# A change to a kernel

A Trainium2 kernel in raw Bass. Each change is traced through the code before it is run; then its result is given, and at the end why.

## The inputs

From the reference program:

~~~python
kernel_name = 'mk_rec_standalone_d1_rec_r8_67ad18'
~~~

The reference program's inputs, by name, type and shape:

~~~text
r_coords: float32 [2048, 10, 2]
r_region_idx: int32 [2048, 10]
r_poi_idx: int32 [2048, 10]
r_car_idx: int32 [2048]
r_week_idx: int32 [2048]
r_time_idx: int32 [2048]
L0_rec_region_tbl: float32 [1250, 8]
L0_rec_poi_tbl: float32 [64, 4]
L0_rec_car_tbl: float32 [62500, 16]
L0_rec_week_tbl: float32 [7, 3]
L0_rec_time_tbl: float32 [1440, 8]
L0_rec_W_rp: float32 [12, 32]
L0_rec_b_rp: float32 [32]
L0_rec_W_co: float32 [2, 8]
L0_rec_b_co: float32 [8]
L0_rec_conv_w: float32 [3, 40, 32]
L0_rec_conv_b: float32 [32]
L0_rec_Wih0: float32 [1024, 59]
L0_rec_Whh0: float32 [1024, 256]
L0_rec_bih0: float32 [1024]
L0_rec_bhh0: float32 [1024]
L0_rec_Wih1: float32 [1024, 256]
L0_rec_Whh1: float32 [1024, 256]
L0_rec_bih1: float32 [1024]
L0_rec_bhh1: float32 [1024]
L0_rec_W1: float32 [256, 512]
L0_rec_b1: float32 [512]
L0_rec_W2: float32 [512, 1024]
L0_rec_b2: float32 [1024]
L0_rec_W3: float32 [1024, 512]
L0_rec_b3: float32 [512]
~~~

## The kernel

This version passes the check below. Parts that the changes do not touch are left out, as marked.

~~~python
from contextlib import ExitStack
import concourse.bass as bass
from concourse import mybir
F32 = mybir.dt.float32
F32R = mybir.dt.float32r
F16 = mybir.dt.float16
BF16 = mybir.dt.bfloat16
I32 = mybir.dt.int32
ALU = mybir.AluOpType
ACT = mybir.ActivationFunctionType
AX = mybir.AxisListType
P = 128
NCOL = 512
# ... lines 14 to 16 left out
DMA = 16
# ... lines 18 to 20 left out
SCALE_FROM = (127 + 14 + 127) * EXP_ONE
UNSCALE_BY = 14 * EXP_ONE
# ... lines 23 to 28 stand in the diff
    def __init__(self, layer, t, counts, bank0, before, slots=None, first=False, last=False, batch=None,
                 x_part=None):
        self.layer, self.t, self.first, self.last = layer, t, first, last
# ... lines 32 to 39 left out
        self.before = before
# ... lines 41 to 51 left out
    def tile(self, t):
        return self.tiles + (8 * t - 2 if t else 0)
# ... lines 54 to 58 left out
def make_cell(base, layer, t, bank0, before, last_t):
    x_part = {(0, 0): 0, (0, 1): 1, (0, 2): 1}.get((layer, t))
    return Cell(layer, t, base.counts(layer, t), bank0, before, first=(t == 0), last=(layer == 1 and t == last_t),
                batch=base.batch, x_part=x_part)
def opening_cells(steps):
    base = Base(0, steps, plain)
    first = make_cell(base, 0, 0, 0, None, steps - 1)
    first.opening = True
# ... lines 67 to 73 stand in the diff
    tiles = 8 * steps - 2
    def cell(base, layer, t, bank0, before):
        return "cell", make_cell(base, layer, t, bank0, before, last_t)
# ... lines 77 to 87 stand in the diff
        yield cell(base, 1, 2, bank, (0, base.tile(4)))
        with eng.Fori(0, steps - 6) as u:
# ... lines 90 to 93 left out
            yield "cell", Cell(0, t, (tile + 8, half + 2, rec + 2, half + 2), bank, (1, tile), slots=(odd, even),
                               batch=n, x_part=2)
            yield "cell", Cell(1, None, (tile, half, rec, rec + 2), bank, (0, tile + 16), slots=(even, odd))
        yield cell(base, 0, last_t - 1, bank, (1, base.tile(last_t - 2)))
# ... lines 98 to 108 left out
        before = (0, base.tiles + tiles)
        if following:
            yield "emb_gates", n + 1, 1
            after = Base(n + 1, steps, reg)
# ... lines 113 to 115 left out
            bank = (bank + 6) % 4
            before = (0, after.tile(1))
            yield "emb_gates", n + 1, 2
            yield cell(base, 1, last_t, bank, before)
            yield cell(after, 0, 1, bank, (1, base.tiles + tiles))
# ... lines 121 to 126 stand in the diff
    yield from body(nbatch - 1, False)
def build(nc, d):
    B, T, _ = d["r_coords"].shape
    REG, D_REG = d["region_tbl"].shape
    POI, D_POI = d["poi_tbl"].shape
    CAR, D_CAR = d["car_tbl"].shape
    WEEK, D_WEEK = d["week_tbl"].shape
# ... lines 134 to 136 left out
    TAPS, D_NV, D_CONV = d["conv_w"].shape
    D_FEAT = D_REG + D_POI + 2
    D_EMB = D_CAR + D_WEEK + D_TIME
    D_X = D_CONV + D_EMB
    GATES, H = d["Whh0"].shape
    HK = H // P
    M = GATES // P
    D1, D2, D3 = d["W1"].shape[1], d["W2"].shape[1], d["W3"].shape[1]
    K1, K2, O = D1 // P, D2 // P, D3 // P
    STEPS = T - TAPS + 1
    NB = B // NCOL
    GR = NCOL // P
# ... lines 149 to 154 left out
    HALF = NCOL // 2
    assert HK == 2 and M == 8 and CH == 2 and D_RP + D_CO == D_NV and D_CONV == Q and D_EMB <= Q
# ... lines 157 to 162 stand in the diff
        def sem(name):
            return ctx.enter_context(nc.semaphore(name))
# ... lines 165 to 169 left out
        coords = sb("coords", [P, NB * GR, T * 2], F32)
        feat = sb("feat", [P, GR, T, D_FEAT], F32)
        emb = sb("emb", [P, GR, 4, Q], F32)
        with ExitStack() as before_chunks:
            poi_all = sb("poi_all", [P, NCOL // SIDES, T], I32, before_chunks)
# ... lines 175 to 181 left out
        emb_tanh = sb("emb_tanh", [P, NCOL], F32)
        emb_in = sb("emb_in", [P, NCOL], F32R)
# ... lines 184 to 188 left out
        b_head = sb("b_head", [P, D3], F32)
# ... lines 190 to 192 left out
        gate_bias = sb("gate_bias", [P, 2, M], F32)
        unscale = sb("unscale", [P, 2, M], F32)
        ident = sb("ident", [P, P], F32)
        before_first = sb("before_first", [P, 1], F32)
        b3_row = sb("b3_row", [P, D3], F32)
        b12 = sb("b12", [P, K2], F32)
# ... lines 199 to 205 stand in the diff
        with ExitStack() as early:
            PAD = (WIN - TAPS) * D_FEAT
            proj_nat = sb("proj_nat", [BIAS_AT + 1, TAPS * D_NV + 1], F32, early)
            proj_t = sb("proj_t", [TAPS * D_NV, PAD + TAPS * D_FEAT + PAD], F32, early)
            proj_bias = sb("proj_bias", [TAPS * D_NV + 1, 1], F32, early)
            conv_w = sb("conv_w", [TAPS * D_NV + 1, TT, D_CONV], F32, early)
# ... lines 212 to 217 stand in the diff
            poi_part = sb("poi_part", [P, 3, D_POI], BF16, early)
            poi_block = sb("poi_block", [P, SIDES, 3, D_POI], BF16, early)
            poi_number = sb("poi_number", [P, 2], F32, early)
            week_tbl = sb("week_tbl", [P, WEEK, D_WEEK], F32, early)
# ... lines 222 to 247 left out
        with ExitStack() as before_head:
            w3 = sb("w3", [P, K2, D3], F32, before_head)
        h_last = sb("h_last", [P, 2, HK, NCOL], F32R)
        y = sb("y", [P, GR, D3], F32)
        acc = ctx.enter_context(nc.psum_tensor("acc", [P, 4, NCOL], F32))
        aux = ctx.enter_context(nc.psum_tensor("aux", [P, 4, NCOL], F32))
        first_idx_in, small_idx_in, later_idx_in = sem("first_idx_in"), sem("small_idx_in"), sem("later_idx_in")
        coords_in, later_coords_in = sem("coords_in"), sem("later_coords_in")
# ... lines 256 to 266 stand in the diff
                                                           sem("block_zeroed"))
        small_zeroed, small_step, small_ready = sem("small_zeroed"), sem("small_step"), sem("small_ready")
# ... lines 269 to 274 left out
        poi_part_step, poi_part_put, poi_block_put = sem("poi_part_step"), sem("poi_part_put"), sem("poi_block_put")
# ... lines 276 to 282 stand in the diff
        wx_acc, wx_hi_put, wx_lo_put = sem("wx_acc"), sem("wx_hi_put"), sem("wx_lo_put")
        emb_copied = sem("emb_copied")
        proj_turned, proj_put = sem("proj_turned"), sem("proj_put")
        band_acc, band_put = sem("band_acc"), sem("band_put")
        conv_bias_acc, conv_bias_put = sem("conv_bias_acc"), sem("conv_bias_put")
        w1_turned, w1_put = sem("w1_turned"), sem("w1_put")
        w12_acc, w12_put = sem("w12_acc"), sem("w12_put")
        head_acc, head_hi_put, head_low_put = sem("head_acc"), sem("head_hi_put"), sem("head_low_put")
# ... lines 291 to 296 stand in the diff
        emb_gates_acc, emb_gates_put = sem("emb_gates_acc"), sem("emb_gates_put")
        conv_acc = sem("conv_acc")
        relu_done, neg_done, tanh_done = sem("relu_done"), sem("neg_done"), sem("tanh_done")
# ... lines 300 to 304 left out
        gate_acc, gate_act = both("gate_acc"), both("gate_act")
# ... lines 306 to 311 left out
        OPENING_TILES = 6
        OWN_STEPS = (WIN, T - WIN)
        tables = {"region": d["region_tbl"], "poi": d["poi_tbl"], "car": d["car_tbl"], "time": d["time_tbl"]}
        EMB_PARTS = [[(j, g, i) for i, g in enumerate((GATE_I, GATE_G, GATE_O))] for j in range(HK)]
        EMB_PARTS.append([(j, GATE_F, 2 * j) for j in range(HK)])
# ... lines 317 to 323 stand in the diff
            return ((n * 3 + HALVES_DMAS) * DMA, (n * 3 * (TT - 1) + PAIR * HALVES_DMAS) * DMA,
                    (n + 1) * (3 * TT * DMA))[part]
        def is_first(n):
            return isinstance(n, int) and n == 0
# ... lines 328 to 347 left out
        def _(sp):
            def load(out, src, loaded):
                sp.dma_start(out, src, allow_slow_non_contiguous=True).then_inc(loaded, DMA)
# ... lines 351 to 356 left out
            load(w1_nat[:, :, :], d["W1"].rearrange("(a p) n -> p a n", p=P), w1_in)
            w2_rows = d["W2"].rearrange("(k p) n -> p k n", p=P)
# ... lines 359 to 380 stand in the diff
            load(coords[:, GR:NB * GR, :], coord_rows[:, GR:NB * GR, :], later_coords_in)
# ... lines 382 to 405 left out
        def _(pool):
# ... lines 407 to 433 left out
            for n in range(NB):
# ... lines 435 to 444 left out
                def gather_steps(begin, end, poi, landed):
                    for t in range(begin, end):
                        for g in range(GR):
                            gather("region", feat[:, g, t, 0:D_REG], idx["region"][:, n * GR + g, t:t + 1], landed)
                            if poi:
                                gather("poi", feat[:, g, t, D_REG:D_REG + D_POI],
                                       idx["poi"][:, n * GR + g, t:t + 1], landed)
                def copy_coords():
                    nc.gpsimd.tensor_copy(feat[:, :, :, D_REG + D_POI:D_FEAT],
                                          coords[:, n * GR:(n + 1) * GR, :].rearrange("p g (t c) -> p g t c", c=2)
                                          ).then_inc(coords_put, 1)
# ... lines 456 to 461 left out
                def copy_emb():
# ... lines 463 to 467 left out
                    pool.wait_ge(emb_rows_in, (n + 1) * (2 * GR * DMA))
                    nc.gpsimd.tensor_copy(emb[:, :, 1:4, :],
                                          emb[:, :, 0, :].unsqueeze(2).to_broadcast([P, GR, 3, Q])
                                          ).then_inc(emb_copied, 1)
# ... lines 472 to 485 stand in the diff
                        gather_steps(t, t + 1, False, landed)
                        pool.wait_ge(landed, (t - (PAIR_WIN if t < WIN else WIN) + 1) * GR * DMA)
# ... lines 488 to 506 left out
        def _(act):
            def load(out, src, loaded):
                act.dma_start(out, src, allow_slow_non_contiguous=True).then_inc(loaded, DMA)
# ... lines 510 to 523 left out
            load(conv_w[TAPS * D_NV:TAPS * D_NV + 1, :, :], d["conv_b"].rearrange("(a s o) -> a s o", a=1, s=1)
# ... lines 525 to 531 stand in the diff
                nc.scalar.copy(proj_t[:, PAD:PAD + TAPS * D_FEAT], aux[0:TAPS * D_NV, 1, 0:TAPS * D_FEAT]
                               ).then_inc(proj_put, 1)
                nc.scalar.copy(proj_bias[:, :], aux[0:TAPS * D_NV + 1, 1, BIAS_AT:BIAS_AT + 1]).then_inc(proj_put, 1)
# ... lines 535 to 539 left out
            def put_w12(m):
                bank = acc[:, (m + 2) % 4, :]
                act.wait_ge(w12_acc, m + 1)
                nc.scalar.copy(w12_t[:, m, :], bank[:, 0:H + 1]).then_inc(w12_put, 1)
            def put_wh_hi(i, begin=0, end=len(QUARTERS)):
                for a in range(begin, end):
                    k, q = QUARTERS[a]
                    act.wait_ge(wh_acc, 4 * i + a + 1)
                    nc.scalar.copy(wh[:, i, HI, k, q * NCOL:(q + 1) * NCOL], aux[:, WH_BANKS[i][a], :]
                                   ).then_inc(wh_hi_put, 1)
# ... lines 550 to 555 left out
            def put_head_hi(a):
                act.wait_ge(head_acc, a + 1)
                nc.scalar.copy(w_head[:, HI, a, :], acc[:, 2 + a, :]).then_inc(head_hi_put, 1)
            def put_turned(out, source, ready, count, put):
                act.wait_ge(ready, count)
                nc.scalar.copy(out, source).then_inc(put, 1)
            def elu_parts(chunk, cols):
                act.wait_ge(conv_acc, chunk + 1)
                if is_first(chunk):
                    act.wait_ge(conv_bias_put, 2)
                else:
                    act.wait_ge(conv_lo_put, chunk)
                nc.scalar.activation(neg_part[:, cols], aux[:, 3, cols], ACT.Relu,
                                     bias=conv_bias_neg[:, 0:1], scale=-1.0).then_inc(neg_done, 1)
                nc.scalar.activation(relu_part[:, cols], aux[:, 3, cols], ACT.Relu,
                                     bias=conv_bias[:, 0:1]).then_inc(relu_done, 1)
# ... lines 572 to 574 left out
            def emb_tanhs(n, source):
                act.wait_ge(emb_turned, n + 1)
# ... lines 577 to 582 stand in the diff
                    nc.scalar.copy(emb_gates[:, g * HK + j, :], aux[:, bank, :]).then_inc(emb_gates_put, 1)
            def cell_acts(s):
                layer = s.layer
                for j in range(HK):
                    if layer == 1:
                        act.wait_ge(h_done[1], ahead + s.half + j - 1)
                    for g in s.gates:
# ... lines 590 to 593 left out
                        else:
                            act.wait_ge(gate_acc[layer], count)
                            source = acc[:, s.bank(j, g), :]
                        m = g * HK + j
                        nc.scalar.activation(gates[layer][:, j, g, :], source,
                                             ACT.Tanh if g == GATE_G else ACT.Sigmoid,
                                             bias=gate_bias[:, layer, m:m + 1],
                                             scale=unscale[:, layer, m:m + 1]).then_inc(gate_act[layer], 1)
# ... lines 602 to 604 left out
            for b in range(2):
# ... lines 606 to 619 stand in the diff
            put_wh_hi(0, 3, 4)
# ... lines 621 to 638 stand in the diff
                    n, c = stage[1:]
# ... lines 640 to 649 left out
        def _(dve):
# ... lines 651 to 655 left out
            nc.vector.memset(one_col[:, :], 1.0).then_inc(one_ready, 1)
# ... lines 657 to 683 left out
            def week_lookup():
                rows = [P, NB * GR, D_WEEK, WEEK]
                dve.wait_ge(small_put, 1)
                dve.wait_ge(week_number_ready, 1)
                nc.vector.tensor_tensor(week_hot[:, :, :], small_idx[:, DAY_AT:DAY_AT + NB * GR].unsqueeze(2)
                                        .to_broadcast([P, NB * GR, WEEK]),
                                        week_number[:, :].unsqueeze(1).to_broadcast([P, NB * GR, WEEK]),
                                        ALU.is_equal).then_inc(week_step, 1)
                dve.wait_ge(week_step, 1)
                dve.wait_ge(week_tbl_in, DMA)
                nc.vector.tensor_tensor(week_part[:, :, :, :], week_hot[:, :, :].unsqueeze(2).to_broadcast(rows),
                                        week_tbl[:, :, :].rearrange("p w d -> p d w").unsqueeze(1).to_broadcast(rows),
                                        ALU.mult).then_inc(week_step, 1)
                dve.wait_ge(week_step, 2)
                nc.vector.tensor_reduce(week_rows[:, :, :], week_part[:, :, :, :], AX.X, ALU.add
                                        ).then_inc(week_put, 1)
            def row_maxima(i):
                dve.wait_ge(w_in[i], DMA)
                nc.vector.tensor_reduce(row_max[:, i, :], w_nat[i][:, :, :], AX.X, ALU.max,
                                        apply_absolute_value=True).then_inc(row_max_done, 1)
# ... lines 704 to 727 left out
            def put_wh_lo(i, begin=0, end=len(QUARTERS)):
                for a in range(begin, end):
                    k, q = QUARTERS[a]
                    cols = slice(q * NCOL, (q + 1) * NCOL)
                    dve.wait_ge(wh_hi_put, 4 * i + a + 1)
                    nc.vector.tensor_tensor(wh[:, i, LO, k, cols], aux[:, WH_BANKS[i][a], :], wh[:, i, HI, k, cols],
                                            ALU.subtract).then_inc(wh_lo_put, 1)
            def put_wx_lo():
                for b in range(4):
                    out, rows = (wx, 3 * Q) if b < 2 else (we, 4 * Q)
                    cols = slice(b % 2 * NCOL, (b % 2 + 1) * NCOL)
                    dve.wait_ge(wx_hi_put, b + 1)
                    nc.vector.tensor_tensor(out[2 * Q:rows, cols], aux[2 * Q:rows, WX_BANKS[b], :],
                                            out[2 * Q:rows, cols].bitcast(F32), ALU.subtract).then_inc(wx_lo_put, 1)
            def put_band():
                dve.wait_ge(band_acc, 1)
                nc.vector.tensor_copy(conv_band[:, :], aux[0:KF, 0, 0:P]).then_inc(band_put, 1)
            def put_conv_bias():
                dve.wait_ge(conv_bias_acc, 1)
                nc.vector.tensor_copy(conv_bias[:, :], aux[:, 1, P:P + 1]).then_inc(conv_bias_put, 1)
# ... lines 748 to 764 stand in the diff
            def put_head_lo(a):
                dve.wait_ge(head_hi_put, a + 1)
# ... lines 767 to 773 stand in the diff
                nc.vector.tensor_scalar(poi_hot[:, 1, :, :], poi_all[:, :, :], float(-POI), poi_number[:, 1:2],
                                        ALU.max, ALU.is_equal).then_inc(poi_step, 1)
                dve.wait_ge(poi_step, 2)
                nc.vector.tensor_tensor(poi_hot[:, 0, :, :], poi_hot[:, 0, :, :], poi_hot[:, 1, :, :], ALU.add
                                        ).then_inc(poi_hot_put, 1)
            def poi_parts():
                dve.wait_ge(poi_tbl_in, SIDES * DMA)
                rest = poi_tbl
                for k in range(3):
                    nc.vector.tensor_copy(poi_part[:, k, :], rest[:, :] if k == 0 else poi_rest[:, k - 1, :]
                                          ).then_inc(poi_part_put, 1)
                    if k < 2:
                        dve.wait_ge(poi_part_put, k + 1)
                        nc.vector.tensor_tensor(poi_rest[:, k, :], rest[:, :] if k == 0 else poi_rest[:, k - 1, :],
                                                poi_part[:, k, :], ALU.subtract).then_inc(poi_part_step, 1)
                        dve.wait_ge(poi_part_step, k + 1)
                dve.wait_ge(block_zeroed, 1)
                dve.wait_ge(poi_part_put, 3)
                for side in range(SIDES):
                    rows = slice(side * POI, (side + 1) * POI)
                    nc.vector.tensor_copy(poi_block[rows, side, :, :], poi_part[rows, :, :]).then_inc(poi_block_put, 1)
            def put_poi():
# ... lines 796 to 803 left out
                for side in range(SIDES):
                    nc.vector.tensor_tensor(feat[:, side * groups:(side + 1) * groups, :, D_REG:D_REG + D_POI],
                                            poi_sum[:, :, side, :].rearrange("p (g t) f -> p g t f", g=groups),
                                            rows[:, :, side, 0, :].rearrange("p (g t) f -> p g t f", g=groups),
                                            ALU.add).then_inc(poi_put, 1)
            def elu(chunk, cols, out, free):
# ... lines 810 to 813 left out
                nc.vector.reciprocal(neg_part[:, cols], neg_part[:, cols]).then_inc(elu_step, 1)
                dve.wait_ge(elu_step, chunk * 4 + 2)
                nc.vector.scalar_tensor_tensor(neg_part[:, cols], tanh_part[:, cols], 2.0, neg_part[:, cols],
                                               ALU.mult, ALU.mult).then_inc(elu_step, 1)
                dve.wait_ge(elu_step, chunk * 4 + 3)
                dve.wait_ge(relu_done, chunk + 1)
# ... lines 820 to 825 left out
                nc.vector.tensor_copy(conv_hi[:, c, to], relu_part[:, cols]).then_inc(conv_hi_put, 1)
                dve.wait_ge(conv_hi_put, chunk + 1)
                nc.vector.tensor_tensor(conv_lo[:, c, to], relu_part[:, cols], conv_hi[:, c, to].bitcast(F32),
# ... lines 829 to 835 stand in the diff
                    nc.vector.tensor_tensor(emb_in[rows, :], emb_tanh[rows, :], emb_in[rows, :].bitcast(F32),
                                            ALU.subtract).then_inc(emb_ready, 1)
            def add_embeddings(s, j, g):
                dve.wait_ge(gate_acc[0], s.tile + s.place(j, g) + 1)
                nc.vector.tensor_tensor(gates[0][:, j, g, :], acc[:, s.bank(j, g), :], emb_gates[:, g * HK + j, :],
                                        ALU.add).then_inc(gate_sum, 1)
            def sums(s, j):
                dve.wait_ge(emb_gates_put, s.batch * M + EMB_BEFORE[j + 1])
                for g in s.gates:
                    add_embeddings(s, j, g)
            def update_c(s, layer, j):
# ... lines 847 to 849 left out
                if layer == 0 and not s.first:
                    if s.opens_f:
                        dve.wait_ge(emb_gates_put, (s.batch + 1) * M)
                    for g in s.gates[0:-1]:
                        add_embeddings(s, j, g)
                dve.wait_ge(gate_act[layer], tile + 2)
# ... lines 856 to 888 left out
            def cell(s):
# ... lines 890 to 906 left out
                else:
# ... lines 908 to 910 left out
                    if not s.leaves:
# ... lines 912 to 954 stand in the diff
                    split_emb(stage[1])
# ... lines 956 to 972 left out
        def _(pe):
            def product_w12(m):
                pe.wait_ge(w2_in[m // 4], DMA)
                if m == 1:
                    pe.wait_ge(small_put, 1)
                if m >= 4:
                    pe.wait_ge(w12_put, m - 3)
                for k in range(K1):
                    mm = nc.tensor.matmul(acc[:, (m + 2) % 4, 0:H + 1], w2[:, k, m * P:(m + 1) * P], w1_t[:, k, :],
                                          start=(k == 0), stop=(k == K1 - 1))
                mm.then_inc(w12_acc, 1)
            def turn_wh(i, free, begin=0):
                layer = 0 if i == 0 else 1
                if begin == 0:
                    pe.wait_ge(w_in[i], DMA)
                    pe.wait_ge(diag_ready[layer], (1, M)[layer])
                for a, ready in enumerate(free, begin):
                    k, q = QUARTERS[a]
                    pe.wait_ge(*ready)
                    for b in range(4):
                        m = 4 * q + b
                        mm = nc.tensor.matmul(aux[:, WH_BANKS[i][a], b * P:(b + 1) * P],
                                              w_nat[i][:, m, k * P:(k + 1) * P], diag[layer][:, m, :],
                                              start=True, stop=True)
                    mm.then_inc(wh_acc, 1)
            def turn_wx(free):
                pe.wait_ge(wx_copied, 3)
                pe.wait_ge(diag_ready[0], 1)
                for b in range(4):
                    first_copy, copies = (0, 3) if b < 2 else (3, 4)
                    pe.wait_ge(*free[b])
                    for i in range(4):
                        m = b % 2 * 4 + i
                        mm = nc.tensor.matmul(aux[0:copies * Q, WX_BANKS[b], i * P:(i + 1) * P],
                                              wx_rep[:, m, first_copy:first_copy + copies, :]
                                              .rearrange("p c k -> p (c k)"), diag[0][:, m, :],
                                              start=True, stop=True)
                    mm.then_inc(wx_acc, 1)
# ... lines 1011 to 1014 left out
            def turn_proj():
                rows, cols = BIAS_AT + 1, TAPS * D_NV + 1
# ... lines 1017 to 1022 stand in the diff
                for s in range(TT):
# ... lines 1024 to 1029 left out
            def poi_rows():
                pe.wait_ge(poi_block_put, SIDES)
# ... lines 1032 to 1037 left out
                                              poi_block[:, :, :, :].rearrange("k s q f -> k (s q f)"),
                                              start=True, stop=True)
# ... lines 1040 to 1046 stand in the diff
                mm.then_inc(head_acc, 1)
# ... lines 1048 to 1055 stand in the diff
                    mm = nc.tensor.transpose(out[0:steps * D_FEAT, g * P:(g + 1) * P],
                                             feat[:, g, begin:begin + steps, :].rearrange("p t f -> p (t f)"),
# ... lines 1058 to 1075 left out
            def cell(s):
# ... lines 1077 to 1082 left out
                for j in range(HK):
                    for g in s.gates:
                        m = g * HK + j
                        rows = slice(m * P, (m + 1) * P)
                        bank = acc[:, s.bank(j, g), :]
                        place = s.place(j, g)
                        opens = place == 0
# ... lines 1090 to 1106 stand in the diff
                        if layer == 0:
                            mm = nc.tensor.matmul(bank, wx[:, rows], x_in[:, s.t, :], start=True,
# ... lines 1109 to 1131 left out
            pe.wait_ge(w1_in, DMA)
            for k in range(K1):
                for a in range(HK):
                    mm = nc.tensor.transpose(acc[:, k // 2, (k % 2 * HK + a) * P:(k % 2 * HK + a + 1) * P],
# ... lines 1136 to 1154 stand in the diff
            pe.wait_ge(first_turned_put, 1)
# ... lines 1156 to 1189 stand in the diff
                    pe.wait_ge(emb_copied, n + 1)
                    turn_emb(aux[:, 2, :])
                elif kind == "emb_gates":
# ... lines 1193 to 1196 left out
                    else:
                        pe.wait_ge(emb_gates_put, n * M + EMB_BEFORE[part])
# ... lines 1199 to 1235 left out
~~~

## The check

Each version is built for the chip and then run in the instruction-level simulator with its race detector on. The run must end, and the outputs must be finite and agree with the reference within bounds. A version can fail by a data race, a semaphore race, a deadlock, NaN or inf, wrong values, a read of memory that it has not written, or a refusal by the build. The simulator fills memory that was never written with NaN and refuses most reads of bytes that still belong to an earlier tile.

## Change 1, to the kernel above

~~~diff
--- before.py
+++ after.py
@@ -23,6 +23,7 @@
 PAIR = 2
 PAIR_WIN = 4
 SIDES = 2
+POI_PIECES = 4
 CAR_AT, TIME_AT, DAY_AT, SMALL = 0, 32, 64, 96
 BIAS_AT = 64
 class Cell:
@@ -67,7 +68,12 @@
     second = make_cell(base, 0, 1, 6 % 4, (0, base.tile(1)), steps - 1)
     second.x_part = None
     second.follows_opening = True
-    return first, second
+    return (first, second) + early_cells(base, steps - 1)
+def early_cells(base, last_t):
+    bank = 14 % 4
+    return (make_cell(base, 1, 0, bank, (0, base.tile(2)), last_t),
+            make_cell(base, 0, 2, (bank + 6) % 4, (1, base.tile(1)), last_t),
+            make_cell(base, 1, 1, (bank + 6) % 4, (0, base.tile(3)), last_t))
 def stages(eng, nbatch, steps):
     snap = eng.snap
     last_t = steps - 1
@@ -77,11 +83,7 @@
     def body(n, following):
         reg = plain if isinstance(n, int) else snap
         base = Base(n, steps, reg)
-        bank = 14 % 4
-        yield cell(base, 1, 0, bank, (0, base.tile(2)))
-        bank = (bank + 6) % 4
-        yield cell(base, 0, 2, bank, (1, base.tile(1)))
-        yield cell(base, 1, 1, bank, (0, base.tile(3)))
+        bank = (14 + 6) % 4
         yield "turn", n, 1
         yield cell(base, 0, 3, bank, (1, base.tile(2)))
         yield "conv", n, 1
@@ -121,6 +123,9 @@
         else:
             yield cell(base, 1, last_t, bank, (1, base.tile(last_t)))
         yield "head", n
+        if following:
+            for early in early_cells(after, last_t):
+                yield "cell", early
     assert tiles * 2 % 4 == 0 and steps > 6
     with eng.Fori(0, nbatch - 1) as n:
         yield from body(n, True)
@@ -157,6 +162,7 @@
     assert POI & (POI - 1) == 0 and TT == 2 * PAIR and PAIR_WIN == PAIR + TAPS - 1
     assert SIDES * POI == P
     assert K1 == 4 and K2 == 8 and O == 4
+    BIASES = 4 * M + K2
     with ExitStack() as ctx:
         def sb(name, shape, dt, stack=ctx):
             return stack.enter_context(nc.sbuf_tensor(name, shape, dt))
@@ -199,7 +205,6 @@
         head_sum = sb("head_sum", [P, D3], F32)
         one_col = sb("one_col", [P, 1], F32)
         b2_col = sb("b2_col", [P, K2], F32)
-        bias_in = sb("bias_in", [P, 2, 2, M], F32)
         row_max = sb("row_max", [P, 3, M], F32)
         exp_bits = sb("exp_bits", [P, 2, M], I32)
         row_scale = sb("row_scale", [P, 2, M], F32)
@@ -212,6 +217,7 @@
             small_raw = sb("small_raw", [SMALL, P], I32, early)
             small_wrap = sb("small_wrap", [SMALL, P], F32, early)
             small_rows = sb("small_rows", [SMALL, 2], F32, early)
+            bias_nat = sb("bias_nat", [BIASES, P], F32, early)
             poi_sum = sb("poi_sum", [P, GR // SIDES * T, SIDES, D_POI], F32, early)
             poi_tbl = sb("poi_tbl", [P, D_POI], F32, early)
             poi_rest = sb("poi_rest", [P, 2, D_POI], F32, early)
@@ -256,11 +262,10 @@
         poi_all_in, poi_tbl_in = sem("poi_all_in"), sem("poi_tbl_in")
         w_in = [sem(f"w_in{i}") for i in range(3)]
         wx_in = sem("wx_in")
-        bias_loaded = sem("bias_loaded")
+        bias_loaded, bias_turned = sem("bias_loaded"), sem("bias_turned")
         proj_in, conv_w_in = sem("proj_in"), sem("conv_w_in")
         week_tbl_in, b1_in = sem("week_tbl_in"), sem("b1_in")
-        w1_in, w2_in, b2_in, w3_in, b3_in = (sem("w1_in"), [sem("w2_in0"), sem("w2_in1")], sem("b2_in"), sem("w3_in"),
-                                             sem("b3_in"))
+        w1_in, w2_in, w3_in, b3_in = sem("w1_in"), [sem("w2_in0"), sem("w2_in1")], sem("w3_in"), sem("b3_in")
         rows_first_in, rows_in = sem("rows_first_in"), [sem("rows0_in"), sem("rows1_in")]
         emb_rows_in = sem("emb_rows_in")
         zeroed, proj_zeroed, proj_t_zeroed, block_zeroed = (sem("zeroed"), sem("proj_zeroed"), sem("proj_t_zeroed"),
@@ -276,7 +281,7 @@
         poi_sum_step, poi_put = sem("poi_sum_step"), sem("poi_put")
         coords_put = sem("coords_put")
         prep, row_max_done = sem("prep"), sem("row_max_done")
-        bias_ready = sem("bias_ready")
+        bias_step, b2_put, bias_ready = sem("bias_step"), sem("b2_put"), sem("bias_ready")
         diag_ready = [sem("diag_ready0"), sem("diag_ready1")]
         wh_acc, wh_hi_put, wh_lo_put = sem("wh_acc"), sem("wh_hi_put"), sem("wh_lo_put")
         wx_copied = sem("wx_copied")
@@ -291,6 +296,7 @@
         b12_ready = sem("b12_ready")
         one_ready, head_sum_step, head_bias_acc, head_bias_put = (sem("one_ready"), sem("head_sum_step"),
                                                                   sem("head_bias_acc"), sem("head_bias_put"))
+        coords_first_put = sem("coords_first_put")
         first_turned, first_turned_put = sem("first_turned"), sem("first_turned_put")
         turned, turned_put = [sem("turned0"), sem("turned1")], [sem("turned0_put"), sem("turned1_put")]
         emb_turned, emb_act, emb_step, emb_ready = sem("emb_turned"), sem("emb_act"), sem("emb_step"), sem("emb_ready")
@@ -317,7 +323,7 @@
         EMB_BEFORE = (0, 3, 6)
         QUARTERS = [(k, q) for k in range(HK) for q in range(2)]
         WX_BANKS = (0, 1, 3, 2)
-        WH_BANKS = ((0, 1, 2, 1), (2, 1, 0, 3), (3, 1, 0, 2))
+        WH_BANKS = ((0, 1, 2, 1), (2, 0, 1, 3), (2, 0, 1, 3))
         acc_read = (gate_sum, gate_act[1])
         HALVES_DMAS = 3 * 2
         def x_count(part, n):
@@ -359,22 +365,20 @@
             for half in range(2):
                 cols = slice(half * (D2 // 2), (half + 1) * (D2 // 2))
                 load(w2[:, :, cols], w2_rows[:, :, cols], w2_in[half])
+            load(w_nat[0][:, :, :], d["Whh0"].rearrange("(m p) k -> p m k", p=P), w_in[0])
             poi_rows_of = d["r_poi_idx"][0:NCOL, :].rearrange("(s b) t -> s (b t)", s=SIDES)
+            piece = NCOL // SIDES * T // POI_PIECES
             for side in range(SIDES):
-                load(poi_all[side * POI:(side + 1) * POI, :, :].rearrange("k b t -> k (b t)"),
-                     poi_rows_of[side:side + 1, :].partition_broadcast(POI)[:, 0, :], poi_all_in)
-            load(w_nat[0][:, :, :], d["Whh0"].rearrange("(m p) k -> p m k", p=P), w_in[0])
+                for i in range(POI_PIECES):
+                    cols = slice(i * piece, (i + 1) * piece)
+                    load(poi_all[side * POI:(side + 1) * POI, :, :].rearrange("k b t -> k (b t)")[:, cols],
+                         poi_rows_of[side:side + 1, cols].partition_broadcast(POI)[:, 0, :], poi_all_in)
             load(wx_nat[:, :, 0:D_X], d["Wih0"].rearrange("(m p) k -> p m k", p=P), wx_in)
             coord_rows = d["r_coords"].rearrange("(g p) t c -> p g (t c)", p=P)
             load(coords[:, 0:GR, :], coord_rows[:, 0:GR, :], coords_in)
-            load(week_tbl[:, :, :].rearrange("p w d -> p (w d)"),
-                 d["week_tbl"].rearrange("(a w) d -> a (w d)", a=1).partition_broadcast(P)[:, 0, :], week_tbl_in)
-            load(w3[:, :, :], d["W3"].rearrange("(k p) n -> p k n", p=P), w3_in)
-            for layer in range(2):
-                for i, k in enumerate(("bih", "bhh")):
-                    load(bias_in[:, layer, i, :], d[f"{k}{layer}"].rearrange("(m p) -> p m", p=P), bias_loaded)
             for i, k in ((1, "Wih1"), (2, "Whh1")):
                 load(w_nat[i][:, :, :], d[k].rearrange("(m p) k -> p m k", p=P), w_in[i])
+            load(w3[:, :, :], d["W3"].rearrange("(k p) n -> p k n", p=P), w3_in)
             load(b3_row[:, :], d["b3"].rearrange("(a n) -> a n", a=1).partition_broadcast(P)[:, 0, :], b3_in)
             load(idx_raw["region"][:, GR:NB * GR, :], rows_of("r_region_idx", GR, NB * GR), later_idx_in)
             load(idx_raw["poi"][:, GR:NB * GR, :], rows_of("r_poi_idx", GR, NB * GR), later_idx_in)
@@ -472,14 +476,13 @@
                 if n == 0:
                     pool.wait_ge(idx_ready, 1)
                     for t in range(PAIR_WIN):
+                        if t >= 2:
+                            pool.wait_ge(rows_first_in, (t - 1) * GR * DMA)
                         gather_steps(t, t + 1, False, rows_first_in)
-                        pool.wait_ge(rows_first_in, (t + 1) * GR * DMA)
-                    pool.wait_ge(coords_in, DMA)
-                    copy_coords()
                     pool.wait_ge(small_put, 1)
                     for g in range(0, GR, 2):
+                        pool.wait_ge(rows_first_in, (PAIR_WIN - 1 + g // 2) * GR * DMA)
                         gather_emb(g, g + 2)
-                        pool.wait_ge(emb_rows_in, (g + 2) * (2 * DMA))
                     copy_emb()
                     for t in range(PAIR_WIN, T):
                         landed = rows_in[0 if t < WIN else 1]
@@ -525,7 +528,13 @@
                  .to_broadcast([1, TT, D_CONV]), conv_w_in)
             for side in range(SIDES):
                 load(poi_tbl[side * POI:(side + 1) * POI, :], d["poi_tbl"], poi_tbl_in)
-            load(b2_col[:, :], d["b2"].rearrange("(k p) -> p k", p=P), b2_in)
+            load(week_tbl[:, :, :].rearrange("p w d -> p (w d)"),
+                 d["week_tbl"].rearrange("(a w) d -> a (w d)", a=1).partition_broadcast(P)[:, 0, :], week_tbl_in)
+            for layer in range(2):
+                for i, k in enumerate(("bih", "bhh")):
+                    row = (layer * 2 + i) * M
+                    load(bias_nat[row:row + M, :], d[f"{k}{layer}"].rearrange("(m p) -> m p", p=P), bias_loaded)
+            load(bias_nat[4 * M:BIASES, :], d["b2"].rearrange("(k p) -> k p", p=P), bias_loaded)
             def put_proj():
                 act.wait_ge(proj_turned, 1)
                 act.wait_ge(proj_t_zeroed, 1)
@@ -577,6 +586,7 @@
                 if not is_first(n):
                     act.wait_ge(emb_ready, n * 2)
                 nc.scalar.activation(emb_tanh[:, :], source, ACT.Tanh).then_inc(emb_act, 1)
+                nc.scalar.activation(emb_in[:, :], source, ACT.Tanh).then_inc(emb_step, 1)
             def put_emb_gates(n, part):
                 for i, (j, g, bank) in enumerate(EMB_PARTS[part]):
                     act.wait_ge(emb_gates_acc, n * M + EMB_BEFORE[part] + i + 1)
@@ -606,14 +616,19 @@
                 act.wait_ge(w1_turned, b + 1)
                 nc.scalar.copy(w1_t[:, 2 * b:2 * b + 2, 0:H],
                                acc[:, b, :].rearrange("p (k a) -> p k a", k=2)).then_inc(w1_put, 1)
+            for m in range(4):
+                put_w12(m)
             put_proj()
-            for m in range(K2):
+            for m in range(4, K2):
                 put_w12(m)
             act.wait_ge(wx_in, DMA)
             for k, first_col, copies, width in ((0, 0, 3, D_CONV), (3, D_CONV, 4, D_EMB)):
                 nc.scalar.copy(wx_rep[:, :, k:k + copies, 0:width],
                                wx_nat[:, :, first_col:first_col + width].unsqueeze(2)
                                .to_broadcast([P, M, copies, width])).then_inc(wx_copied, 1)
+            act.wait_ge(coords_in, DMA)
+            nc.scalar.copy(feat[:, :, :, D_REG + D_POI:D_FEAT],
+                           coords[:, 0:GR, :].rearrange("p g (t c) -> p g t c", c=2)).then_inc(coords_first_put, 1)
             put_wx_hi()
             put_wh_hi(0, 0, 3)
             put_turned(feat_t[0:KP, 0, :], aux[0:KP, 0, :], first_turned, 1, first_turned_put)
@@ -621,18 +636,19 @@
             elu_parts(0, slice(0, HALF))
             put_head_hi(0)
             diagonal1()
-            put_head_hi(1)
             emb_tanhs(0, acc[:, 0, :])
             put_wh_hi(1)
-            act.wait_ge(bias_ready, 1)
-            first, second = opening_cells(STEPS)
-            cell_acts(first)
+            put_wh_hi(2)
             for part in range(3):
                 put_emb_gates(0, part)
-            put_wh_hi(2)
+            act.wait_ge(bias_ready, 1)
+            first, *others = opening_cells(STEPS)
+            cell_acts(first)
             put_turned(feat_t[0:KP, 1, :], acc[0:KP, 0, :], turned[0], 1, turned_put[0])
+            put_head_hi(1)
             elu_parts(1, slice(0, HALF))
-            cell_acts(second)
+            for s in others:
+                cell_acts(s)
             for stage in stages(act, NB, STEPS):
                 kind = stage[0]
                 if kind == "turn":
@@ -748,17 +764,25 @@
                 dve.wait_ge(conv_bias_put, 1)
                 nc.vector.tensor_scalar(conv_bias_neg[:, :], conv_bias[:, :], -1.0, None, ALU.mult
                                         ).then_inc(conv_bias_put, 1)
+            def add_biases():
+                dve.wait_ge(bias_turned, 1)
+                bias = aux[:, 3, 0:4 * M].rearrange("p (l i m) -> p l i m", l=2, i=2)
+                nc.vector.tensor_copy(gate_bias[:, :, :], bias[:, :, 0, :]).then_inc(bias_step, 1)
+                nc.vector.tensor_copy(b2_col[:, :], aux[:, 3, 4 * M:BIASES]).then_inc(b2_put, 1)
+                dve.wait_ge(bias_step, 1)
+                nc.vector.tensor_tensor(gate_bias[:, :, :], gate_bias[:, :, :], bias[:, :, 1, :], ALU.add
+                                        ).then_inc(bias_ready, 1)
             def add_head_bias():
                 dve.wait_ge(w12_put, K2)
-                dve.wait_ge(b2_in, DMA)
+                dve.wait_ge(b2_put, 1)
                 nc.vector.tensor_tensor(b12[:, :], w12_t[:, :, H], b2_col[:, :], ALU.add).then_inc(b12_ready, 1)
-            def sum_head_bias(begin, end):
-                if begin == 0:
-                    dve.wait_ge(w3_in, DMA)
-                    dve.wait_ge(b12_ready, 1)
-                    nc.vector.tensor_scalar(head_sum[:, :], w3[:, 0, :], b12[:, 0:1], None, ALU.mult
-                                            ).then_inc(head_sum_step, 1)
-                for k in range(max(begin, 1), end):
+            def sum_head_bias():
+                dve.wait_ge(w3_in, DMA)
+                add_head_bias()
+                dve.wait_ge(b12_ready, 1)
+                nc.vector.tensor_scalar(head_sum[:, :], w3[:, 0, :], b12[:, 0:1], None, ALU.mult
+                                        ).then_inc(head_sum_step, 1)
+                for k in range(1, K2):
                     dve.wait_ge(head_sum_step, k)
                     nc.vector.scalar_tensor_tensor(head_sum[:, :], w3[:, k, :], b12[:, k:k + 1], head_sum[:, :],
                                                    ALU.mult, ALU.add).then_inc(head_sum_step, 1)
@@ -767,7 +791,7 @@
                 nc.vector.tensor_tensor(w_head[:, LO, a, :], acc[:, 2 + a, :], w_head[:, HI, a, :].bitcast(F32),
                                         ALU.subtract).then_inc(head_low_put, 1)
             def poi_one_hot():
-                dve.wait_ge(poi_all_in, SIDES * DMA)
+                dve.wait_ge(poi_all_in, SIDES * POI_PIECES * DMA)
                 dve.wait_ge(number_ready, 2 * SIDES)
                 nc.vector.tensor_scalar(poi_hot[:, 0, :, :], poi_all[:, :, :], float(POI - 1), poi_number[:, 0:1],
                                         ALU.min, ALU.is_equal).then_inc(poi_step, 1)
@@ -829,7 +853,6 @@
                                         ALU.subtract).then_inc(conv_lo_put, 1)
             def split_emb(n):
                 dve.wait_ge(emb_act, n + 1)
-                nc.vector.tensor_copy(emb_in[:, :], emb_tanh[:, :]).then_inc(emb_step, 1)
                 dve.wait_ge(emb_step, n + 1)
                 for q in (1, 3):
                     rows = slice(q * Q, (q + 1) * Q)
@@ -912,43 +935,42 @@
                         update_h(s, layer, 1)
             indices(0, "region", REG, slice(0, GR), (first_idx_in, DMA))
             small_indices()
+            week_lookup()
+            poi_parts()
+            add_biases()
+            row_maxima(0)
+            row_scales(0)
+            poi_one_hot()
             put_band()
             put_conv_bias()
-            poi_parts()
-            poi_one_hot()
-            row_maxima(0)
-            row_scales(0)
-            week_lookup()
             put_poi()
             put_wx_lo()
-            add_head_bias()
+            row_maxima(1)
             put_wh_lo(0)
-            dve.wait_ge(bias_loaded, 4 * DMA)
-            nc.vector.tensor_tensor(gate_bias[:, :, :], bias_in[:, :, 0, :], bias_in[:, :, 1, :],
-                                    ALU.add).then_inc(bias_ready, 1)
-            elu(0, slice(0, HALF), (0, slice(0, HALF)), ())
-            sum_head_bias(0, K2 // 2)
-            put_head_lo(0)
-            row_maxima(1)
             row_maxima(2)
             row_scales(1)
-            put_head_lo(1)
+            elu(0, slice(0, HALF), (0, slice(0, HALF)), ())
+            put_head_lo(0)
             split_emb(0)
             put_wh_lo(1)
-            first, second = opening_cells(STEPS)
+            put_wh_lo(2)
+            first, second, third, fourth, fifth = opening_cells(STEPS)
             cell(first)
-            sum_head_bias(K2 // 2, K2)
-            put_wh_lo(2)
+            put_head_lo(1)
             elu(1, slice(0, HALF), (0, slice(HALF, NCOL)), ())
-            dve.wait_ge(head_bias_acc, 1)
-            dve.wait_ge(b3_in, DMA)
-            nc.vector.tensor_tensor(b_head[:, :], acc[:, 1, :], b3_row[:, :], ALU.add).then_inc(head_bias_put, 1)
             cell(second)
             dve.wait_ge(x_second_put, HALVES_DMAS * DMA)
             later = slice(GR, NB * GR)
             indices(1, "region", REG, later, (later_idx_in, 2 * DMA))
+            cell(third)
+            cell(fourth)
+            sum_head_bias()
             dve.wait_ge(idx_ready, 2)
             indices(2, "poi", POI, later, (later_idx_in, 2 * DMA))
+            cell(fifth)
+            dve.wait_ge(head_bias_acc, 1)
+            dve.wait_ge(b3_in, DMA)
+            nc.vector.tensor_tensor(b_head[:, :], aux[:, 0, :], b3_row[:, :], ALU.add).then_inc(head_bias_put, 1)
             for stage in stages(dve, NB, STEPS):
                 kind = stage[0]
                 if kind == "turn_emb":
@@ -1017,6 +1039,10 @@
                 pe.wait_ge(proj_in, (2 * TAPS + 2) * DMA)
                 nc.tensor.transpose(aux[0:cols, 1, 0:rows], proj_nat[:, :], ident[0:rows, 0:rows]
                                     ).then_inc(proj_turned, 1)
+            def turn_biases():
+                pe.wait_ge(bias_loaded, 5 * DMA)
+                nc.tensor.transpose(aux[:, 3, 0:BIASES], bias_nat[:, :], ident[0:BIASES, 0:BIASES]
+                                    ).then_inc(bias_turned, 1)
             def band():
                 pe.wait_ge(proj_put, 2)
                 pe.wait_ge(conv_w_in, 2 * DMA)
@@ -1040,7 +1066,7 @@
                 mm.then_inc(poi_acc, 1)
             def product_head(a):
                 pe.wait_ge(w3_in, DMA)
-                pe.wait_ge(w12_put, K2)
+                pe.wait_ge(w12_put, K2) if a == 0 else pe.wait_ge(gate_act[0], 3 + a)
                 for k in range(K2):
                     mm = nc.tensor.matmul(acc[:, 2 + a, :], w12_t[:, k, a * P:(a + 1) * P], w3[:, k, :],
                                           start=(k == 0), stop=(k == K2 - 1))
@@ -1048,8 +1074,7 @@
             def sum_head_bias():
                 pe.wait_ge(one_ready, 1)
                 pe.wait_ge(head_sum_step, K2)
-                pe.wait_ge(gate_act[0], OPENING_TILES)
-                nc.tensor.matmul(acc[:, 1, :], one_col[:, 0:1].to_broadcast([P, P]), head_sum[:, :], start=True,
+                nc.tensor.matmul(aux[:, 0, :], one_col[:, 0:1].to_broadcast([P, P]), head_sum[:, :], start=True,
                                  stop=True).then_inc(head_bias_acc, 1)
             def turn_steps(out, begin, steps, done):
                 for g in range(GR):
@@ -1090,17 +1115,17 @@
                         if s.opening:
                             if place >= 4:
                                 pe.wait_ge(gate_act[0], place - 3)
-                            elif place >= HK:
-                                pe.wait_ge(head_low_put, place - 1)
+                            elif place == HK:
+                                pe.wait_ge(head_low_put, 1)
                         elif place >= 4:
                             pe.wait_ge(acc_read[layer], s.tile + (place - 3))
                         elif s.follows_opening:
-                            if place < HK:
-                                pe.wait_ge(gate_act[0], place + 3)
+                            if place == 1:
+                                pe.wait_ge(head_low_put, HK)
                             elif place == HK:
                                 pe.wait_ge(turned_put[0], 1)
                             else:
-                                pe.wait_ge(head_bias_put, 1)
+                                pe.wait_ge(gate_act[0], (3, None, None, OPENING_TILES)[place])
                         else:
                             before_layer, before_end = s.before
                             pe.wait_ge(acc_read[before_layer], before_end + (place - 3))
@@ -1136,19 +1161,20 @@
                                              w1_nat[:, a, k * P:(k + 1) * P], ident[:, :])
                 if k % 2 == 1:
                     mm.then_inc(w1_turned, 1)
-            turn_proj()
             pe.wait_ge(w1_put, 2)
             pe.wait_ge(b1_in, DMA)
-            product_w12(0)
-            product_w12(1)
+            for m in range(4):
+                product_w12(m)
+            turn_proj()
+            turn_biases()
+            for m in range(4, K2):
+                product_w12(m)
             band()
-            for m in range(2, K2):
-                product_w12(m)
             poi_rows()
-            turn_wx([(band_put, 1), (conv_bias_put, 1), (conv_bias_put, 1), (poi_put, SIDES)])
+            turn_wx([(band_put, 1), (conv_bias_put, 1), (bias_ready, 1), (poi_put, SIDES)])
             turn_wh(0, [(wx_lo_put, 1), (wx_lo_put, 2), (wx_lo_put, 4)])
             pe.wait_ge(rows_first_in, GR * PAIR_WIN * DMA)
-            pe.wait_ge(coords_put, 1)
+            pe.wait_ge(coords_first_put, 1)
             pe.wait_ge(wh_lo_put, 1)
             turn_steps(aux[:, 0, :], 0, PAIR_WIN, first_turned)
             turn_wh(0, [(wh_lo_put, 2)], begin=3)
@@ -1156,34 +1182,39 @@
             pe.wait_ge(wx_lo_put, 3)
             conv_pair(0)
             product_head(0)
-            product_head(1)
             pe.wait_ge(emb_copied, 1)
             turn_emb(acc[:, 0, :])
-            turn_wh(1, [(wh_lo_put, 3), (wh_lo_put, 4), (first_turned_put, 1), (relu_done, 1)])
+            turn_wh(1, [(wh_lo_put, 3), (first_turned_put, 1), (wh_lo_put, 4), (relu_done, 1)])
+            turn_wh(2, [(wh_lo_put, 5), (wh_lo_put, 6), (wh_lo_put, 7), (wh_lo_put, 8)])
             pe.wait_ge(emb_ready, 2)
-            first, second = opening_cells(STEPS)
-            cell(first)
-            pe.wait_ge(wh_lo_put, 7)
+            pe.wait_ge(wh_lo_put, 11)
             for part in range(3):
                 if part:
                     pe.wait_ge(emb_gates_put, EMB_BEFORE[part])
                 emb_product(0, part)
-            turn_wh(2, [(wh_lo_put, 8), (emb_gates_put, 5), (emb_gates_put, 7), (emb_gates_put, M)])
+            first, second, *others = opening_cells(STEPS)
+            cell(first)
             pe.wait_ge(rows_in[0], rows_count(0, 0))
             pe.wait_ge(gate_act[0], OPENING_TILES - 1)
             turn_steps(acc[:, 0, :], PAIR, PAIR_WIN, turned[0])
-            sum_head_bias()
+            product_head(1)
             pe.wait_ge(turned_put[0], 1)
-            pe.wait_ge(wh_lo_put, 9)
+            pe.wait_ge(wh_lo_put, 12)
             conv_pair(1)
             cell(second)
-            pe.wait_ge(wh_lo_put, 12)
+            for s in others:
+                cell(s)
+            pe.wait_ge(emb_gates_put, M)
+            sum_head_bias()
             for stage in stages(pe, NB, STEPS):
                 kind = stage[0]
                 if kind == "turn":
                     n, c = stage[1:]
                     pe.wait_ge(rows_in[c], rows_count(n, c))
-                    pe.wait_ge(coords_put, n + 1)
+                    if is_first(n):
+                        pe.wait_ge(coords_first_put, 1)
+                    else:
+                        pe.wait_ge(coords_put, n)
                     turn_steps(aux[:, c, :], c * TT, WIN, turned[c])
                 elif kind == "turn_emb":
                     n = stage[1]
~~~

### Trace

1. The hunks in order.
 - Constant `POI_PIECES = 4`.
 - `early_cells`: cells (1,0), (0,2), (1,1) leave the head of `body`. They go before the loop for batch 0 and after "head" for batch n+1.
 - `BIASES` = 4·8+8 = 40. `bias_in` goes and `bias_nat` [40,P] comes in the `early` stack. Semaphores `bias_turned`, `bias_step`, `b2_put`, `coords_first_put` are new; `b2_in` goes.
 - `WH_BANKS` rows 1 and 2 become (2,0,1,3).
 - SP: loads reordered, poi_all in 8 DMAs.
 - Pool: gather throttling loosened, the batch 0 coords copy removed.
 - ACT: bias loads, a second Tanh into `emb_in`, the coords copy, new opening order.
 - DVE: `add_biases`, `sum_head_bias` whole and late, new order, `b_head` from aux bank 0.
 - PE: `turn_biases`, later `product_head(1)`, new opening waits, the head bias in aux 0, coords waits.

2. Do the early cells keep sequence and banks? Before, body n began with bank 14%4=2 for (1,0), then (2+6)%4=0 for (0,2) and (1,1). `early_cells` gives 2, 0, 0, and `bank = (14 + 6) % 4` = 0 continues. With `following`, `after` = Base(n+1). The last body yields none. Same sequence.

3. Biases. Five DMAs increment `bias_loaded`: four rows groups of 8 and one of 8, at rows 0, 8, 16, 24, 32. `pe.wait_ge(bias_loaded, 5 * DMA)` is the full total. All 40 rows are written before the transpose into aux bank 3, columns 0:40. The DVE view is l,i,m with column (l·2+i)·8+m, matching `row`. The next printed writer of bank 3 is `turn_wx` b=2, waiting `(bias_ready, 1)`. The b2 copy precedes that increment on DVE, whose queue is strict FIFO. Fine.

4. Could PE, ACT and DVE deadlock before `turn_wx`? PE: w12 0–3, proj, biases, w12 4–7 waiting w12_put 1..4. ACT: w12 0–3, put_proj, w12 4–7. DVE: of the other engines, add_biases waits only on PE's transpose. No cycle in the printed lines.

5. aux banks. `turn_wh(1)` uses 2,0,1,3: bank 2 was wh0 quarter 2, wh_lo_put 3; bank 0 was the first turn, first_turned_put 1; bank 1 was wh0 quarter 3, wh_lo_put 4; bank 3 was conv_pair(0), relu_done 1. `turn_wh(2)` on the same banks waits wh_lo_put 5, 6, 7, 8. The embedding products use banks 0, 1, 2 after wh_lo_put 11, which covers quarters 2, 0, 1 of i=2. Bank 3 for conv_pair(1) waits 12. Each is covered.

6. acc banks. First cell: places 0..5 on banks 0,1,2,3,0,1. Bank 2 holds head 0, waiting head_low_put 1. Bank 3 no longer holds head 1. `product_head(1)` in bank 3 waits gate_act[0] ≥ 3+1 = 4, the read of place 3. `turn_steps` in bank 0 waits 5. Second cell, bank0 = 2: place 0 on bank 2 waits 3, place 1 on bank 3 waits head_low_put 2, place 2 on bank 0 waits turned_put, place 3 on bank 1 waits index 3 = 6. All match.

7. Head bias in aux 0: `pe.wait_ge(emb_gates_put, M)` covers ACT's last read there. DVE reads it after its fifth cell. Later PE stages follow DVE sums that come after that read, so reuse is ordered. Whether `w12_t` shares memory with something written between is in omitted allocation lines and is not guessed.

8. `emb_in` written by ACT: `emb_ready, n * 2` covers DVE's earlier access. `emb_turned` n+1 comes from PE after its earlier products (matmuls complete in program order, as the Trainium skill's TensorE page says). DVE waits both emb_act and emb_step. Ordered.

9. Coords. ACT waits coords_in and copies columns D_REG+D_POI up; PE waits coords_first_put 1 before the first turn. Batch n ≥ 1 waits coords_put ≥ n, since Pool no longer counts batch 0. In the loop's first trip the wait is 0, and the first turn already waited the new semaphore. Closed.

10. poi_all: 2·4 DMAs; the wait is 8·16 = 128, the full sum. Splitting is harmless.

11. Pool gathers, with GR = 4. Old: `gather_steps(t, t + 1, ...)` then `pool.wait_ge(rows_first_in, (t + 1) * GR * DMA)`: after t=0, 64 issued and 64 waited; after t=3, 256 and 256. At every wait nothing later was in flight on that semaphore.
 New: t=0 and t=1 issue 8 gathers, up to 128. At t=2, `pool.wait_ge(rows_first_in, (t - 1) * GR * DMA)` waits 64. At t=3, 192 issued and the wait is 128. At g=0, 256 issued and the wait is (3+0)·64 = 192. At g=2 the wait is 256, full.
 Can different increments meet the value 64? Eight DMAs each post 16 on one semaphore. The Trainium skill's DMA page says each engine posts its own +1 independently and that a wait for an earlier DMA can be filled by a later one's increments. So 64 can be reached with steps 0 and 1 partly landed each, and nothing fixes which gathers satisfied it.

12. Does anything make that partial wait harmless to the detector? The data is safe: PE waits `GR * PAIR_WIN * DMA` = 256, and `copy_emb` waits all of emb_rows_in. The wait is a throttle only. But the check counts a wait that different increments can meet as a failure by itself. The kernel elsewhere uses separate semaphores per part (`w2_in`, `first_idx_in`/`later_idx_in`, `coords_in`/`later_coords_in`) and keeps waits at the full issued total, as in `pool.wait_ge(landed, ...)` after each step. The new lines are the exception.

13. Weighing: cells, banks, biases and embedding copies close. What remains is the wait for 64 at t=2 with up to 128 pending, met early in the run on every schedule as unordered increments. A semaphore race is expected there; the remaining doubt is whether DMAs of one Pool queue are treated as completing in order.

Verdict before the run: it fails with a semaphore race (chance of passing: 36 in 100).

### Result

The version failed with a semaphore race.

~~~text
SemaphoreRace: Pool (I-279) waits for semaphore $122 rows_first_in >= 64, which can be met by Pool (I-255) (incremented it to 16), Pool (I-258) (incremented it to 32), Pool (I-261) (incremented it to 48), Pool (I-264) (incremented it to 64) and also by Pool (I-267) (incremented it to 80), Pool (I-270) (incremented it to 96), Pool (I-273) (incremented it to 112), Pool (I-276) (incremented it to 128): on hardware the wait may pass after either.
~~~

## Trying a fix

Steps 11 to 13 found this: the t=2 wait for `rows_first_in` >= 64 (I-279) can be filled by I-255 to I-264 or I-267 to I-276. The waits for 128 and 192 share the slip. Even and odd steps need separate semaphores, each waited at its issued total.

~~~diff
--- before.py
+++ after.py
@@ -267,5 +267,6 @@
         week_tbl_in, b1_in = sem("week_tbl_in"), sem("b1_in")
         w1_in, w2_in, w3_in, b3_in = sem("w1_in"), [sem("w2_in0"), sem("w2_in1")], sem("w3_in"), sem("b3_in")
-        rows_first_in, rows_in = sem("rows_first_in"), [sem("rows0_in"), sem("rows1_in")]
+        rows_first_in = [sem("rows_first_even_in"), sem("rows_first_odd_in")]
+        rows_in = [sem("rows0_in"), sem("rows1_in")]
         emb_rows_in = sem("emb_rows_in")
         zeroed, proj_zeroed, proj_t_zeroed, block_zeroed = (sem("zeroed"), sem("proj_zeroed"), sem("proj_t_zeroed"),
@@ -478,9 +479,9 @@
                     for t in range(PAIR_WIN):
                         if t >= 2:
-                            pool.wait_ge(rows_first_in, (t - 1) * GR * DMA)
-                        gather_steps(t, t + 1, False, rows_first_in)
+                            pool.wait_ge(rows_first_in[t % 2], t // 2 * GR * DMA)
+                        gather_steps(t, t + 1, False, rows_first_in[t % 2])
                     pool.wait_ge(small_put, 1)
                     for g in range(0, GR, 2):
-                        pool.wait_ge(rows_first_in, (PAIR_WIN - 1 + g // 2) * GR * DMA)
+                        pool.wait_ge(rows_first_in[g // 2], PAIR_WIN // 2 * GR * DMA)
                         gather_emb(g, g + 2)
                     copy_emb()
@@ -1174,5 +1175,6 @@
             turn_wx([(band_put, 1), (conv_bias_put, 1), (bias_ready, 1), (poi_put, SIDES)])
             turn_wh(0, [(wx_lo_put, 1), (wx_lo_put, 2), (wx_lo_put, 4)])
-            pe.wait_ge(rows_first_in, GR * PAIR_WIN * DMA)
+            for landed in rows_first_in:
+                pe.wait_ge(landed, PAIR_WIN // 2 * GR * DMA)
             pe.wait_ge(coords_first_put, 1)
             pe.wait_ge(wh_lo_put, 1)
~~~

At t=2 and t=3 each semaphore has 64 issued and 64 awaited; at g=0 and g=2, 128 and 128. Later increments are issued after the wait, so none can fill it early. The same steps stay in flight, and PE still waits for all 16 gathers. One more semaphore is used. A left-out use of `rows_first_in` would break, and the reordered opening may hide a second fault, such as reuse of memory under `w12_t`; passing is still the likelier outcome. Chance of passing: 70 in 100.

The patched version read memory that it had not written, or went out of bounds.

~~~text
RuntimeError: Attempt to read data for sbuf tensor w12_t (id: 82) accessed memory that's potentially conflicting with
  - tanh_c1 (line 168, 
~~~

### A second try, on top of the first

The semaphore race on `rows_first_in` is gone; a second fault that it hid now shows. A read of `w12_t` meets bytes that belong to `tanh_c1`; the message is cut there. The allocations are left out, so `w12_t` likely lies in a stack whose space is reused, and `tanh_c1` is likely layer 1's, first written in cell (1,0). Change 1 moved `add_head_bias`, which reads `w12_t[:, :, H]`, from before `put_wh_lo(0)` into `sum_head_bias`, after `cell(third)` and `cell(fourth)`. PE's last read, `product_head(1)`, precedes the third cell. The repair must read `w12_t` before layer 1 starts. `b12` and `head_sum` are printed as permanent, and `w3` gives way only to tiles such as `h_last`, so only the `b12` addition has to move; the sums can stay late.

~~~diff
--- before.py
+++ after.py
@@ -780,5 +780,4 @@
             def sum_head_bias():
                 dve.wait_ge(w3_in, DMA)
-                add_head_bias()
                 dve.wait_ge(b12_ready, 1)
                 nc.vector.tensor_scalar(head_sum[:, :], w3[:, 0, :], b12[:, 0:1], None, ALU.mult
@@ -947,4 +946,5 @@
             put_poi()
             put_wx_lo()
+            add_head_bias()
             row_maxima(1)
             put_wh_lo(0)
~~~

After `put_wx_lo`, ACT has already made all eight `w12_put` increments and `add_biases` has issued the `b2_put` one, so the addition adds no cycle of waits. The late sum then reads only `b12`, `w3` and its own `head_sum`. The doubt is in left-out allocations: `product_head(1)` still reads `w12_t` after the first cell has begun, and `indices(2, ...)` now runs after a layer 1 cell, so another overlap may appear. Passing is likelier than not. Chance of passing: 69 in 100.

The patched version passed the check.

The pass confirms both patches together; it was a simulator run, not one on a chip. The waits on `rows_first_in` now equal their issued totals and keep the change's overlap, and DVE reads `w12_t` before the opening cells. PE still reads it in `product_head(1)`, after the first cell and before the third. Only the late place of `add_head_bias` is given up; the sums stay late. The second message names `w12_t` and `tanh_c1` but not the instruction that read. Only DVE's read in `add_head_bias` was moved, so the pass points to that one. The allocations and the first write of `tanh_c1` are left out, so the order of the two tiles in their shared bytes is inferred.

## Why change 1 failed

For the race the tries were right. The deciding rule stands in the message, and the DMA page of the Trainium skill agrees: DMAs in flight on one semaphore can fill each other's count. The kernel before the change waited `(t + 1) * GR * DMA` after each step, always the full issued total.

The second fault follows another rule: where tiles take turns in one space, the last read of the earlier must come before the first write of the later. The kernel before the change kept it by calling `add_head_bias` ahead of `put_wh_lo(0)` and every cell.

On a chip the Pool wait may pass early, but the printed code reads no row behind it: PE waits 256 and `copy_emb` waits for `emb_rows_in`. As far as the race goes, results would likely stand and only the throttle loosens. Whether the descriptor rings need that throttle is not printed. Not run on a chip.

The trace in hindsight. The forecast was right about the race. Step 11 decided it, and step 12 correctly separated the safe data from the checker's rule. The doubt in step 13, whether one Pool queue's DMAs count as completing in order, is settled for the checker: they do not. Step 13 was wrong to count the head bias among the biases that close and to call the race all that remained: a second fault lay behind it, in the late read of `w12_t`. Step 7 had named that very question and left it open, as the allocations are left out. Step 6 rested on the left-out body of `s.bank`, and the end of step 7 on unprinted stages. The patched version keeps the acc waits of step 6 and the aux 0 lines of step 7, so its pass supports both for the simulated run.

To carry over. When a wait after each group of DMAs is moved to trail the issue by one group on the same semaphore, compare every waited value with the total issued by then; a smaller value races where increments that it does not count are ordered neither after the wait nor after the increments that it counts. When a read is moved later, check also which tiles may have taken over its bytes by then.
